# A change to a kernel

A Trainium2 kernel in Tile for eight cores. Each change is traced through the code before it is run; then its result is given, and at the end why.

## The inputs

From the reference program:

~~~python
kernel_name = 'mk_decoder_preln_d1_seqx_r8_06e241'
~~~

The reference program's inputs, by name, type and shape, before any split over the cores:

~~~text
x: bfloat16 [32, 64, 256]
ctx_1024: bfloat16 [32, 64, 128]
L0_attn_Wq: bfloat16 [256, 2048]
L0_attn_Wk: bfloat16 [256, 2048]
L0_attn_Wv: bfloat16 [256, 2048]
L0_attn_Ww: bfloat16 [256, 2048]
L0_attn_cq: bfloat16 [2048, 4]
L0_attn_ck: bfloat16 [2048, 4]
L0_attn_cv: bfloat16 [2048, 4]
L0_attn_Wf1: bfloat16 [256, 128]
L0_attn_Wf2: bfloat16 [128, 2048]
L0_attn_Wb: bfloat16 [256, 16]
L0_attn_Wg1: bfloat16 [256, 128]
L0_attn_Wg2: bfloat16 [128, 2048]
L0_attn_bg2: bfloat16 [2048]
L0_attn_norm_w: bfloat16 [128]
L0_attn_Wo: bfloat16 [2048, 256]
L0_xattn_Wq: bfloat16 [256, 2048]
L0_xattn_Wk: bfloat16 [128, 2048]
L0_xattn_Wv: bfloat16 [128, 2048]
L0_xattn_Wo: bfloat16 [2048, 256]
L0_xattn_gq: bfloat16 [128]
L0_xattn_gk: bfloat16 [128]
L0_ffn_gate_w: bfloat16 [8, 256]
L0_ffn_expert_w: bfloat16 [8, 256, 256]
L0_ffn_expert_b: bfloat16 [8, 256]
~~~

## The kernel

This version passes the check below.

~~~python
from contextlib import ExitStack
import ml_dtypes
import numpy as np
from concourse import mybir
import concourse.bass as bass
from concourse.kernels.custom_comms.mesh import tile_mesh_allgather_device
BF = mybir.dt.bfloat16
F16 = mybir.dt.float16
F32 = mybir.dt.float32
F32R = mybir.dt.float32r
U16 = mybir.dt.uint16
ACT = mybir.ActivationFunctionType
ALU = mybir.AluOpType
AX = mybir.AxisListType
CAP = 1.0e30
SCALE = 128 ** -0.5
def input_shard_spec():
    c = ("core_a", "core_b", "hbm")
    return {"x": (c, None, None), "ctx_1024": (c, None, None)}
def _consts():
    idx = np.arange(128)
    b, s = idx // 64, idx % 64
    ch = s // 32
    same = (b[:, None] == b[None, :]) & (ch[:, None] == ch[None, :])
    ident = np.eye(128)
    m1 = np.where(same, np.where(idx[:, None] <= idx[None, :], 0.5, -0.5), 0.0)
    rb, rh, rs = idx // 64, (idx % 64) // 32, idx % 32
    base = np.where(
        b[:, None] == rb[None, :],
        np.where(s[:, None] >= 32, -0.5, np.where(s[:, None] > rs[None, :], -1.0, 0.0)),
        0.0,
    )
    sel = (b[:, None] == rb[None, :]) & (s[:, None] == rs[None, :])
    mask1 = (same & (idx[:, None] <= idx[None, :])) * 1.0
    ch_, cb_ = idx // 64, (idx % 64) // 32
    mask2 = ((rh[:, None] == ch_[None, :]) & (rb[:, None] == cb_[None, :])) * 1.0
    a = (rh[None, :] == 0) * 1.0
    cat = np.concatenate(
        [ident, m1, base * a, base * (1 - a), sel * a, sel * (1 - a), np.ones((128, 128))], axis=1
    ).astype(ml_dtypes.bfloat16)
    f = np.concatenate([np.eye(128), mask1 * SCALE, mask2 * SCALE], axis=1).astype(np.float32)
    pm = np.concatenate([np.tile(mask1, (1, 4)), np.tile(mask2, (1, 2))], axis=1).astype(np.uint16)
    return cat, pm, f
def kernel(tc, ins, outs):
    nc = tc.nc
    V, S, G, T = nc.vector, nc.scalar, nc.gpsimd, nc.tensor
    out = outs[0]
    cat, pm, fc = _consts()
    cat_d = nc.inline_tensor(cat, name="kc_cat")
    pm_d = nc.inline_tensor(pm, name="kc_pm")
    fc_d = nc.inline_tensor(fc, name="kc_f")
    with ExitStack() as st:
        cp = st.enter_context(tc.tile_pool(name="const", bufs=1))
        wp = st.enter_context(tc.tile_pool(name="work", bufs=2))
        psA = st.enter_context(tc.tile_pool(name="psA", bufs=2, space=bass.MemoryType.PSUM))
        psB = st.enter_context(tc.tile_pool(name="psB", bufs=2, space=bass.MemoryType.PSUM))
        psC = st.enter_context(tc.tile_pool(name="psC", bufs=3, space=bass.MemoryType.PSUM))
        ps2 = st.enter_context(tc.tile_pool(name="ps2", bufs=1, space=bass.MemoryType.PSUM))
        def mkpt(pool, tag):
            def f(name, dt=F32):
                n = 512 if dt in (F32, F32R) else 1024
                return pool.tile([128, n], dt, tag=tag, name=name + tag)
            return f
        ptA, ptB, ptC = mkpt(psA, "A"), mkpt(psB, "B"), mkpt(psC, "C")
        pts = (ptA, ptB)
        def merge(*gens):
            gens = list(gens)
            while gens:
                for g in list(gens):
                    try:
                        next(g)
                    except StopIteration:
                        gens.remove(g)
                yield
        def run(*gens):
            gens = [list(g) if isinstance(g, tuple) else [g, 1] for g in gens]
            while gens:
                for g in list(gens):
                    for _ in range(g[1]):
                        try:
                            next(g[0])
                        except StopIteration:
                            gens.remove(g)
                            break
        def P(shape, dt, name, tag=None):
            return cp.tile(shape, dt, name=name, tag=tag or name)
        def W(shape, dt, name, tag=None):
            return wp.tile(shape, dt, name=name, tag=tag or name)
        def W3(shape, dt, name, tag=None):
            return wp.tile(shape, dt, name=name, tag=tag or name, bufs=2)
        def W4(shape, dt, name):
            return wp.tile(shape, dt, name=name, tag=name, bufs=3)
        last_ln = [None]
        last_T = {}
        def act(o, i, f, **kw):
            ins_ = S.activation(o, i, f, **kw)
            if f in (ACT.Exp, ACT.Tanh, ACT.Silu):
                tc.add_manual_dep(ins_.ins, last_ln[0].ins.name,
                                  mybir.DependencyInfo(mybir.DependencyClass.NoSync, mybir.DependencyReason.DATA), reason="table order")
            if f == ACT.Silu:
                last_ln[0] = ins_
            return ins_
        mhalf = P([128, 8], F32, "mhalf")
        G.memset(mhalf[:], -0.5)
        S.preload_act_table_set("softplus")
        xs = P([128, 2, 256], BF, "xs")
        nc.sync.dma_start(out=xs[:], in_=ins["x"][:, :, :].rearrange("b s d -> (b s) d").rearrange("(a p) d -> p a d", p=128))
        cst = P([128, 896], BF, "cst")
        nc.scalar.dma_start(out=cst[:], in_=cat_d[:, :])
        ident, m1, m2a, m2b, sela, selb, ones = [cst[:, i * 128:(i + 1) * 128] for i in range(7)]
        def ld2(key, n, name):
            t = P([128, 2, n], BF, name)
            nc.sync.dma_start(out=t[:], in_=ins[key][:, :].rearrange("(a p) n -> p a n", p=128))
            return t
        wf1 = ld2("L0_attn_Wf1", 128, "wf1")
        wf2 = W([128, 2048], BF, "wf2", "ex")
        nc.sync.dma_start(out=wf2[:], in_=ins["L0_attn_Wf2"][:, :])
        cr = W([16, 3, 512], BF, "cr", "E")
        for i, k in enumerate(("cv", "ck", "cq")):
            nc.scalar.dma_start(out=cr[:, i, :], in_=ins["L0_attn_" + k][:, :].rearrange("(h p) i -> h (p i)", p=128))
        br = P([16, 128], BF, "br")
        nc.scalar.dma_start(out=br[:], in_=ins["L0_attn_bg2"][:].rearrange("(h p) -> h p", p=128))
        wq = [{k: W([128, 2, 512], BF, "W" + k) for k in "wkqv"} for _ in range(4)]
        def loadW(r):
            for k in "wkqv":
                nc.sync.dma_start(out=wq[r][k][:], in_=ins["L0_attn_W" + k][:, r * 512:(r + 1) * 512].rearrange("(a p) n -> p a n", p=128))
        wg1 = ld2("L0_attn_Wg1", 128, "wg1")
        wb = ld2("L0_attn_Wb", 16, "wb")
        loadW(0)
        cx = P([128, 2, 128], BF, "cx")
        nc.sync.dma_start(out=cx[:], in_=ins["ctx_1024"][:, :, :].rearrange("b s d -> (b s) d").rearrange("(a p) d -> p a d", p=128))
        xwkv = P([128, 2, 2048], BF, "xwkv")
        nc.sync.dma_start(out=xwkv[:, 0], in_=ins["L0_xattn_Wk"][:, :])
        wg2 = [W([128, 512], BF, "wg2") for _ in range(4)]
        def loadg(r):
            nc.sync.dma_start(out=wg2[r][:], in_=ins["L0_attn_Wg2"][:, r * 512:(r + 1) * 512])
        loadg(0)
        fcs = P([128, 384], F32, "fcs")
        nc.sync.dma_start(out=fcs[:], in_=fc_d[:, :])
        eyef, mk1, mk2 = fcs[:, 0:128], fcs[:, 128:256], fcs[:, 256:384]
        vr = P([3, 128], BF, "vr")
        for i, k in enumerate(("L0_attn_norm_w", "L0_xattn_gq", "L0_xattn_gk")):
            nc.sync.dma_start(out=vr[i:i + 1, :], in_=ins[k][:].rearrange("(a p) -> a p", a=1))
        pmk = P([128, 768], U16, "pmk")
        nc.sync.dma_start(out=pmk[:], in_=pm_d[:, :])
        loadW(1)
        loadg(1)
        wo = P([128, 16, 256], BF, "wo")
        nc.sync.dma_start(out=wo[:], in_=ins["L0_attn_Wo"][:, :].rearrange("(h p) n -> p h n", p=128))
        xwk, xwv = xwkv[:, 0], xwkv[:, 1]
        xwq = [W([128, 2, 512], BF, "xwq", "W" + k) for k in "wkqv"]
        raw = P([128, 2, 16, 128], F16, "raw")
        l = P([128, 2, 2048], F16, "l")
        xwo = P([128, 16, 256], BF, "xwo", "l")
        eb = P([8, 256], BF, "eb")
        gw8 = P([8, 256], BF, "gw8")
        def late_loads(r):
            if r == 1:
                nc.sync.dma_start(out=xwkv[:, 1], in_=ins["L0_xattn_Wv"][:, :])
                nc.sync.dma_start(out=eb[:], in_=ins["L0_ffn_expert_b"][:, :])
                nc.sync.dma_start(out=gw8[:], in_=ins["L0_ffn_gate_w"][:, :])
            if r in (1, 2):
                loadW(r + 1)
                loadg(r + 1)
            if r == 3:
                for c in range(4):
                    nc.sync.dma_start(out=xwq[c][:], in_=ins["L0_xattn_Wq"][:, c * 512:(c + 1) * 512].rearrange("(a p) n -> p a n", p=128))
        one = P([128, 1], F32, "one")
        V.memset(one[:], 1.0)
        def layernorm(src, dst, a, tag):
            s6 = W([128, 6], F32, "s6" + tag)
            mv = W([128, 2], F32, "mv" + tag)
            V.bn_stats(s6[:], src)
            V.bn_aggr(mv[:], s6[:])
            V.tensor_scalar(mv[:, 1:2], mv[:, 1:2], 1e-5, None, op0=ALU.add)
            yield
            G.tensor_tensor(mv[:, 1:2], mv[:, 1:2], mhalf[:, 0:1], op=ALU.pow)
            V.tensor_scalar(dst, src, mv[:, 0:1], mv[:, 1:2], op0=ALU.subtract, op1=ALU.mult)
        def keep_warm(src, n):
            p = ptC("warm")
            for _ in range(n):
                T.matmul(p[:], id16[:], src, start=True, stop=True)
        def transpose_tok(hn, d, a):
            p = pts[a]("ptr", F16)
            for k in range(2):
                T.transpose(p[:, k * 128:(k + 1) * 128], hn[:, k * 128:(k + 1) * 128], id16[:])
            V.tensor_copy(d[:, :, a * 128:(a + 1) * 128], p[:, 0:256].rearrange("p (k t) -> p k t", k=2))
        id16 = P([128, 128], F16, "id16")
        V.tensor_copy(id16[:], ident)
        hT = P([128, 2, 256], F16, "hT")
        def ln1(a):
            hn = W([128, 256], F16, "hn")
            yield from layernorm(xs[:, a, :], hn[:], a, "1")
            transpose_tok(hn, hT, a)
        for _ in merge(ln1(0), ln1(1)):
            pass
        def rank1(w, name):
            p = ptC("pr" + name)
            for k in range(2):
                T.matmul(p[:, 0:256], w[:, k, :], hT[:, k, :], start=(k == 0), stop=(k == 1))
            d = P([128, 256], F16, name)
            V.tensor_copy(d[:], p[:, 0:256])
            return d
        f1T = rank1(wf1, "f1T")
        for c in range(4):
            for a in range(2):
                sl = slice(c * 512, (c + 1) * 512)
                p = pts[a]("pz")
                T.matmul(p[:], f1T[:, a * 128:(a + 1) * 128], wf2[:, sl], start=True, stop=True)
                last_ln[0] = S.activation(l[:, a, sl], p[:], ACT.Softplus, scale=-1.0)
        cw = {}
        for i, k in enumerate(("cv", "ck", "cq")):
            p = ptC("pcw", BF)
            v = cr[:, i, :].rearrange("h (p i) -> h i p", i=4)
            for j in range(4):
                T.transpose(p[:, j * 16:(j + 1) * 16], v[:, j, :], ident[0:16, 0:16])
            cw[k] = P([128, 16, 4], BF, "cw" + k)
            V.tensor_scalar(cw[k][:], p[:, 0:64].rearrange("p (i h) -> p h i", i=4), 0.5, None, op0=ALU.mult)
        pv_ = ptC("pvec", BF)
        T.transpose(pv_[:, 0:16], br[:], ident[0:16, 0:16])
        T.transpose(pv_[:, 16:19], vr[:], ident[0:3, 0:3])
        bgh = P([128, 16], F32, "bgh")
        V.tensor_scalar(bgh[:], pv_[:, 0:16], 0.5, None, op0=ALU.mult)
        nrm = P([128, 4], F32, "nrm")
        V.tensor_copy(nrm[:, 0:3], pv_[:, 16:19])
        V.tensor_scalar(nrm[:, 3:4], nrm[:, 1:2], nrm[:, 2:3], SCALE, op0=ALU.mult, op1=ALU.mult)
        nw, gqk = nrm[:, 0:1], nrm[:, 3:4]
        g1T = rank1(wg1, "g1T")
        pb = ptC("pb")
        for a in range(2):
            for k in range(2):
                T.matmul(pb[:, a * 16:(a + 1) * 16], hT[:, k, a * 128:(a + 1) * 128], wb[:, k, :], start=(k == 0), stop=(k == 1))
        beta = P([128, 2, 16], F32, "beta")
        bv = beta[:].rearrange("p a h -> p (a h)")
        act(bv, pb[:, 0:32], ACT.Tanh, scale=0.5)
        V.tensor_scalar(bv, bv, 0.5, 0.5, op0=ALU.mult, op1=ALU.add)
        pads = []
        for i in range(4):
            t = P([128, 2, 4, 68], F16, f"pad{i}")
            V.memset(t[:], 0.0)
            pads.append(t)
        npad = [0]
        c1 = P([128, 2, 16], F32, "c1")
        c1b = P([128, 2, 16], F16, "c1b")
        c2 = P([128, 2, 8], F32, "c2")
        rd = {}
        CW = {"w": "cv", "v": "cv", "q": "cq", "k": "ck"}
        def conv_round(r):
            qk = {k: W3([128, 4, 256], F16, "c" + k) for k in "wkqv"}
            gT = W3([128, 4, 256], F16, "gT")
            sub = {k: W3([128, 2, 4, 2, 32], F16, "sub" + k) for k in "wkv"}
            tk = {k: (W3([128, 4, 2, 128], F16, "t" + k), W3([128, 2, 2, 128], F16, "u" + k)) for k in "wv"}
            rd[r] = (qk, gT, sub, tk)
            hs = slice(r * 4, r * 4 + 4)
            rn = W([128, 2, 4], F32, "rn")
            diags = {}
            def mkdiag(hp, k):
                h0 = r * 4 + hp * 2
                d = diags[hp, k] = W([128, 8, 128], BF, "dg" + k)
                G.affine_select(
                    d[:], cw[k][:, h0:h0 + 2, :].rearrange("p h i -> p (h i)").unsqueeze(2).to_broadcast([128, 8, 128]),
                    pattern=[[0, 8], [-1, 128]], compare_op=ALU.is_equal, fill=0.0, base=0, channel_multiplier=1)
            def proj(hp, k):
                p = ptC("pp")
                for j in range(2):
                    for kk in range(2):
                        T.matmul(p[:, j * 256:(j + 1) * 256], wq[r][k][:, kk, (hp * 2 + j) * 128:(hp * 2 + j + 1) * 128], hT[:, kk, :],
                                 start=(kk == 0), stop=(kk == 1))
                pad = pads[npad[0] % 4]
                npad[0] += 1
                src = p[:].rearrange("p (j b t) -> p j b t", j=2, b=4)
                if r == 0 or k == "q":
                    V.tensor_copy(pad[:, :, :, 4:68], src)
                else:
                    S.activation(pad[:, :, :, 4:68], src, ACT.Copy)
                return pad
            def taps(hp, k, pad):
                pc = ptC("pc")
                for j in range(2):
                    for i in range(4):
                        T.matmul(pc[:, j * 256:(j + 1) * 256], diags[hp, CW[k]][:, j * 4 + i, :], pad[:, j, :, 1 + i:65 + i],
                                 start=(i == 0), stop=(i == 3))
                qv = qk[k][:, hp * 2:hp * 2 + 2, :].rearrange("p h t -> p (h t)")
                if r == 0:
                    act(qv, pc[:], ACT.Silu, scale=2.0)
                else:
                    th = W([128, 512], F32, "th")
                    act(th[:], pc[:], ACT.Tanh)
                    V.scalar_tensor_tensor(qv, th[:], 1.0, pc[:], op0=ALU.add, op1=ALU.mult)
                if k in sub:
                    G.tensor_copy(sub[k][:, hp], qk[k][:, hp * 2:hp * 2 + 2, :].rearrange("p j (b t) -> p b j t", b=4)[:, :, :, 0:32])
                if k in tk:
                    nc.sync.dma_start_transpose(tk[k][0][:, hp * 2:hp * 2 + 2].rearrange("p j a c -> p (j a) c"),
                                                qk[k][:, hp * 2:hp * 2 + 2, :].rearrange("p j t -> p (j t)"))
                    nc.sync.dma_start_transpose(tk[k][1][:, hp], sub[k][:, hp].rearrange("p b j t -> p (b j t)"))
            def ssq(hp):
                w2 = W([128, 2, 256], BF, "w2")
                V.tensor_tensor(w2[:], qk["w"][:, hp * 2:hp * 2 + 2, :], qk["w"][:, hp * 2:hp * 2 + 2, :], op=ALU.mult)
                pss = ptC("pss")
                for a in range(2):
                    for j in range(2):
                        c = a * 2 + j
                        T.matmul(pss[:, c:c + 1], w2[:, j, a * 128:(a + 1) * 128], ones[:, 0:1], start=True, stop=True)
                V.tensor_scalar(rn[:, :, hp * 2:hp * 2 + 2], pss[:, 0:4].rearrange("p (a j) -> p a j", a=2), 1e-6, None, op0=ALU.add)
            def gate(hp):
                p = ptC("pg")
                for j in range(2):
                    T.matmul(p[:, j * 256:(j + 1) * 256], wg2[r][:, (hp * 2 + j) * 128:(hp * 2 + j + 1) * 128], g1T[:], start=True, stop=True)
                for j in range(2):
                    h = r * 4 + hp * 2 + j
                    act(gT[:, hp * 2 + j, :], p[:, j * 256:(j + 1) * 256], ACT.Tanh, scale=0.5, bias=bgh[:, h:h + 1])
                gv = gT[:, hp * 2:hp * 2 + 2, :].rearrange("p h t -> p (h t)")
                G.tensor_scalar(gv, gv, 0.5, 0.5, op0=ALU.mult, op1=ALU.add)
            units = [(hp, k) for hp in range(2) for k in "wkqv"]
            prev = None
            for n, (hp, k) in enumerate(units):
                if k == "w":
                    for kk in ("cv", "ck", "cq"):
                        mkdiag(hp, kk)
                pad = proj(hp, k)
                if prev is not None:
                    taps(*prev)
                    if prev[1] == "k":
                        ssq(prev[0])
                prev = (hp, k, pad)
                if n == 1:
                    late_loads(r)
                yield
            taps(*prev)
            yield
            rv = rn[:].rearrange("p a h -> p (a h)")
            G.tensor_tensor(rv, rv, mhalf[:, 0:8], op=ALU.pow)
            G.tensor_tensor(c1[:, :, hs], rn[:], beta[:, :, hs], op=ALU.mult)
            G.tensor_copy(c1b[:, :, hs], c1[:, :, hs])
            gate(0)
            yield
            pc2 = ptC("pc2")
            cpair = c1b[:, :, hs].rearrange("p a (g j) -> p a g j", j=2)
            T.matmul(pc2[:, 0:4], sela, cpair[:, :, :, 0], start=True, stop=False)
            T.matmul(pc2[:, 0:4], selb, cpair[:, :, :, 1], start=False, stop=True)
            V.tensor_copy(c2[:, :, r * 2:r * 2 + 2], pc2[:, 0:4].rearrange("p (a g) -> p a g", a=2))
            gate(1)
            yield
        zp = []
        for i in range(2):
            a2 = P([128, 4, 128], F32R, f"a2m{i}")
            r2 = P([128, 4, 128], F16, f"r2m{i}")
            r1 = P([128, 4, 128], F16, f"r1m{i}")
            V.memset(a2[:].bitcast(F32), 0.0)
            V.memset(r2[:], 0.0)
            V.memset(r1[:], 0.0)
            zp.append((a2, r2, r1))
        mk2x = P([128, 4, 2, 32], F32, "mk2x")
        for g in range(2):
            V.tensor_copy(mk2x[:, 2 * g:2 * g + 2], mk2.rearrange("p (j b t) -> p j b t", j=2, b=2))
        acc1 = ps2.tile([128, 2, 256], F32, name="acc1", tag="acc")
        for a in range(2):
            T.matmul(acc1[:, a, :], ident, xs[:, a, :], start=(a == 0), stop=(a == 1), skip_group_check=True)
        nz = [0]
        def half2(ap):
            return ap.rearrange("p g (b t) -> p g b t", b=2)[:, :, :, 32:64]
        def attn_group(r, a):
            qk, gT, sub, tk = rd[r]
            pt = pts[a]
            h0 = r * 4
            hs = slice(h0, h0 + 4)
            sl = slice(h0 * 128, (h0 + 4) * 128)
            tok = slice(a * 128, (a + 1) * 128)
            a2m, r2m, r1m = zp[a]
            def pair0(k, g):
                return sub[k][:, g, 2 * a:2 * a + 2].rearrange("p b j t -> p (b j t)")
            lh = l[:, a, sl].rearrange("p (g j m) -> p g j m", g=2, j=2)
            px = pt("px")
            T.matmul(px[:], m1, l[:, a, sl], start=True, stop=True)
            px2 = pt("px2")
            T.matmul(px2[:, 0:256], m2a, lh[:, :, 0, :], start=True, stop=False)
            T.matmul(px2[:, 0:256], m2b, lh[:, :, 1, :], start=False, stop=True)
            yield
            for g in range(2):
                T.matmul(px2[:, 256 + g * 128:384 + g * 128], pair0("k", g), half2(qk["q"][:, 2 * g:2 * g + 2, tok]), start=True, stop=True,
                         skip_group_check=True)
            pA = pt("pA")
            for h in range(4):
                T.matmul(pA[:, h * 128:(h + 1) * 128], qk["k"][:, h, tok], qk["q"][:, h, tok], start=True, stop=True)
            A1 = W([128, 512], F32R, "A1")
            V.tensor_tensor(A1[:].rearrange("p (h t) -> p h t", h=4), pA[:].rearrange("p (h t) -> p h t", h=4),
                            mk1.unsqueeze(1).to_broadcast([128, 4, 128]), op=ALU.mult)
            V.tensor_tensor(half2(a2m[:]), px2[:, 256:512].rearrange("p (g b t) -> p g b t", g=4, b=2),
                            mk2x[:], op=ALU.mult)
            ex = W([128, 2, 512], F32, "ex")
            act(ex[:, 0, :], px[:], ACT.Exp)
            ex2 = W([128, 256], F32, "ex2")
            act(ex2[:], px2[:, 0:256], ACT.Exp)
            act(ex[:, 1, :], px[:], ACT.Exp, scale=-1.0)
            G.tensor_scalar(ex[:, 1, :], ex[:, 1, :], CAP, None, op0=ALU.min)
            yield
            E = W([128, 768], F32R, "E")
            V.tensor_scalar(ex[:, 0, :], ex[:, 0, :], CAP, None, op0=ALU.min)
            for h in range(4):
                V.scalar_tensor_tensor(E[:, h * 128:(h + 1) * 128], ex[:, 0, h * 128:(h + 1) * 128], c1[:, a, h0 + h:h0 + h + 1],
                                       tk["w"][0][:, h, a], op0=ALU.mult, op1=ALU.mult)
            for g in range(2):
                V.scalar_tensor_tensor(E[:, 512 + g * 128:640 + g * 128], ex2[:, g * 128:(g + 1) * 128], c2[:, a, r * 2 + g:r * 2 + g + 1],
                                       tk["w"][1][:, g, a], op0=ALU.mult, op1=ALU.mult)
            yield
            pS = pt("pS")
            for h in range(4):
                o = pS[:, h * 128:(h + 1) * 128]
                T.matmul(o, A1[:, h * 128:(h + 1) * 128], E[:, h * 128:(h + 1) * 128], start=True, stop=False)
                T.matmul(o, a2m[:, h, :], E[:, 512 + (h // 2) * 128:640 + (h // 2) * 128], start=False, stop=True)
            sc = W([128, 4, 128], F32, "sc")
            mx = W([128, 4], F32, "mx")
            for h in range(4):
                V.tensor_tensor_reduce(sc[:, h, :], ex[:, 1, h * 128:(h + 1) * 128], pS[:, h * 128:(h + 1) * 128], 1.0, -3.0e38,
                                       ALU.mult, ALU.max, mx[:, h:h + 1])
            yield
            V.tensor_scalar(mx[:], mx[:], -1.0, None, op0=ALU.mult)
            sm = W([128, 4], F32, "sm")
            aw = W([128, 4, 128], F16, "aw")
            for h in range(4):
                act(aw[:, h, :], sc[:, h, :], ACT.Exp, bias=mx[:, h:h + 1], accum_out=sm[:, h:h + 1])
            yield
            ET = W([128, 768], F32R, "ET")
            for lo, hi in ((0, 512), (512, 768)):
                pET = pt("pET")
                for c in range(lo, hi, 128):
                    T.transpose(pET[:, c - lo:c - lo + 128], E[:, c:c + 128].bitcast(F32), eyef)
                S.activation(ET[:, lo:hi], pET[:, 0:hi - lo], ACT.Copy)
            yield
            Pt = W([128, 512], F32R, "Pt")
            V.tensor_tensor(Pt[:], ex[:, 1, :], aw[:].rearrange("p h t -> p (h t)"), op=ALU.mult)
            pPT = pt("pPT")
            for h in range(4):
                T.transpose(pPT[:, h * 128:(h + 1) * 128], Pt[:, h * 128:(h + 1) * 128].bitcast(F32), eyef)
            PT = W([128, 4, 128], F32R, "PT")
            S.activation(PT[:].rearrange("p h t -> p (h t)"), pPT[:], ACT.Copy)
            yield
            pR = pt("pR")
            for h in range(4):
                T.matmul(pR[:, h * 128:(h + 1) * 128], ET[:, h * 128:(h + 1) * 128], PT[:, h, :], start=True, stop=True)
            pR2 = pt("pR2")
            for g in range(2):
                T.matmul(pR2[:, g * 128:(g + 1) * 128], ET[:, 512 + g * 128:640 + g * 128], half2(PT[:, 2 * g:2 * g + 2, :]), start=True, stop=True)
            V.copy_predicated(r1m[:].rearrange("p h t -> p (h t)"), pmk[:, 0:512], pR[:])
            V.tensor_tensor(half2(r2m[:]), pR2[:, 0:256].rearrange("p (g b t) -> p g b t", g=4, b=2),
                            pmk[:, 512:768].rearrange("p (g b t) -> p g b t", g=4, b=2), op=ALU.mult)
            yield
            pO = pt("pO")
            for h in range(4):
                o = pO[:, h * 128:(h + 1) * 128]
                T.matmul(o, r1m[:, h, :], tk["v"][0][:, h, a], start=True, stop=False)
                T.matmul(o, r2m[:, h, :], tk["v"][1][:, h // 2, a], start=False, stop=True)
            ss = W([128, 8], F32, "ss")
            for h in range(4):
                S.activation(W([128, 128], BF, "sqj")[:], pO[:, h * 128:(h + 1) * 128], ACT.Square, accum_out=ss[:, h:h + 1])
            yield
            G.tensor_tensor(ss[:, 4:8], sm[:], sm[:], op=ALU.mult)
            G.tensor_scalar(ss[:, 4:8], ss[:, 4:8], 1e-5, None, op0=ALU.mult)
            V.scalar_tensor_tensor(ss[:, 0:4], ss[:, 0:4], 1.0 / 128, ss[:, 4:8], op0=ALU.mult, op1=ALU.add)
            G.tensor_tensor(ss[:, 0:4], ss[:, 0:4], mhalf[:, 0:4], op=ALU.pow)
            og = W([128, 4, 128], F16, "og")
            V.tensor_tensor(og[:], pO[:].rearrange("p (h d) -> p h d", h=4), ss[:, 0:4].unsqueeze(2).to_broadcast([128, 4, 128]), op=ALU.mult)
            yield
            pOT = pt("pOT", F16)
            for h in range(4):
                T.transpose(pOT[:, h * 128:(h + 1) * 128], og[:, h, :], id16[:])
            oT = last_T["o"] = W([128, 4, 128], F16, "oT")
            V.scalar_tensor_tensor(oT[:], pOT[:, 0:512].rearrange("p (h t) -> p h t", h=4), nw, gT[:, :, tok], op0=ALU.mult, op1=ALU.mult)
            for h in range(4):
                T.matmul(acc1[:, a, :], oT[:, h, :], wo[:, h0 + h, :], start=False, stop=(r == 3 and h == 3),
                         skip_group_check=True)
        kx = P([128, 16, 256], F16, "kx")
        vT = P([128, 16, 256], F16, "vT", "vx")
        cT = P([128, 256], BF, "cT")
        kr = P([128, 2, 16], F32, "kr")
        def key_sums():
            pcx = ptB("pcx", BF)
            for a in range(2):
                T.transpose(pcx[:, a * 128:(a + 1) * 128], cx[:, a, :], ident)
            V.tensor_copy(cT[:], pcx[:, 0:256])
            for c in range(4):
                for a in range(2):
                    p = ptB("pkx")
                    T.matmul(p[:], cT[:, a * 128:(a + 1) * 128], xwk[:, c * 512:(c + 1) * 512], start=True, stop=True)
                    S.activation(raw[:, a, c * 4:c * 4 + 4].rearrange("p h d -> p (h d)"), p[:], ACT.Copy)
                    for h in range(c * 4, c * 4 + 4):
                        V.tensor_tensor_reduce(W([128, 128], BF, "kj")[:], raw[:, a, h], raw[:, a, h], 1.0 / 128, 1e-5, ALU.mult, ALU.add, kr[:, a, h:h + 1])
                    if c % 2:
                        krs = kr[:, a, (c - 1) * 4:(c + 1) * 4]
                        G.tensor_tensor(krs, krs, mhalf[:, 0:8], op=ALU.pow)
                    yield
        def keys():
            for c in range(4):
                for a in range(2):
                    kn = raw[:, a, c * 4:c * 4 + 4]
                    V.tensor_tensor(kn, kn, kr[:, a, c * 4:c * 4 + 4].unsqueeze(2).to_broadcast([128, 4, 128]), op=ALU.mult)
                    pk = ptC("pkT", F16)
                    for h in range(4):
                        T.transpose(pk[:, h * 128:(h + 1) * 128], kn[:, h, :], id16[:])
                    S.activation(kx[:, c * 4:c * 4 + 4, a * 128:(a + 1) * 128], pk[:, 0:512].rearrange("p (h t) -> p h t", h=4), ACT.Copy, scale=gqk)
                    if a:
                        yield
        gwT = P([128, 2, 8], F32, "gwT")
        def values():
            pgw = ptC("pgw", BF)
            for k in range(2):
                T.transpose(pgw[:, k * 8:(k + 1) * 8], gw8[:, k * 128:(k + 1) * 128], ident[0:8, 0:8])
            V.tensor_copy(gwT[:].rearrange("p k e -> p (k e)"), pgw[:, 0:16])
            for h in range(0, 16, 2):
                p = ptC("pvT")
                for j in range(2):
                    T.matmul(p[:, j * 256:(j + 1) * 256], xwv[:, (h + j) * 128:(h + j + 1) * 128], cT[:], start=True, stop=True)
                S.activation(vT[:, h:h + 2, :].rearrange("p h s -> p (h s)"), p[:], ACT.Copy)
                if h % 4:
                    yield
        vw = []
        def value_out():
            nc.sync.dma_start(out=xwo[:], in_=ins["L0_xattn_Wo"][:, :].rearrange("(h p) n -> p h n", p=128))
            tags = ["dgcv", "dgck", "dgcq"] * 2 + ["Wk", "Wv"]
            for half in range(2):
                for b in range(4):
                    t = W([128, 4, 256], F16, "vw", tags[half * 4 + b])
                    vw.append(t)
                    for g in range(0, 4, 2):
                        p = ptC("pvw")
                        for i in range(2):
                            for j in range(2):
                                h = (half * 4 + g + i) * 2 + j
                                T.matmul(p[64 * j:64 * j + 64, i * 256:(i + 1) * 256], vT[:, h, b * 64:(b + 1) * 64], xwo[:, h, :], start=True, stop=True)
                        o = t[:, g:g + 2, :].rearrange("p g n -> p (g n)")
                        if g:
                            V.tensor_copy(o, p[:])
                        else:
                            S.activation(o, p[:], ACT.Copy)
                    if b % 2:
                        yield
        ew = P([128, 8, 2, 256], BF, "ew", "xwkv")
        def load_late():
            nc.sync.dma_start(out=ew[:], in_=ins["L0_ffn_expert_w"][:, :, :].rearrange("e (a p) n -> p e a n", p=128))
            yield
        h2T = [P([128, 2, 128], F16, f"h2T{a}") for a in range(2)]
        qx = [None, None]
        rq = P([128, 2, 16], F32, "rq")
        def ln2(a):
            hn2 = W([128, 256], F16, "hn2", "hn")
            yield from layernorm(acc1[:, a, :], hn2[:], a, "2")
            p = pts[a]("ptr2", F16)
            for k in range(2):
                T.transpose(p[:, k * 128:(k + 1) * 128], hn2[:, k * 128:(k + 1) * 128], id16[:])
            V.tensor_copy(h2T[a][:], p[:, 0:256].rearrange("p (k t) -> p k t", k=2))
            yield
        def qx_half(hh, a):
            h0 = hh * 8
            q2s = []
            for hq in range(2):
                p = ptC("pqx")
                for j in range(4):
                    h = h0 + hq * 4 + j
                    for k in range(2):
                        T.matmul(p[:, j * 128:(j + 1) * 128], xwq[h // 4][:, k, (h % 4) * 128:(h % 4) * 128 + 128], h2T[a][:, k, :], start=(k == 0), stop=(k == 1))
                qv = qx[a][:, h0 + hq * 4:h0 + hq * 4 + 4, :]
                S.activation(qv.rearrange("p h t -> p (h t)"), p[:], ACT.Copy)
                q2 = W([128, 4, 128], BF, "q2", "sq")
                if hh:
                    S.activation(q2[:].rearrange("p h t -> p (h t)"), p[:], ACT.Square)
                else:
                    V.tensor_tensor(q2[:], qv, qv, op=ALU.mult)
                q2s.append(q2)
                yield
            pq1 = pts[a]("pq1")
            for c in range(8):
                T.matmul(pq1[:, c:c + 1], q2s[c // 4][:, c % 4, :], ones[:, 0:1], start=True, stop=True)
            rqs = rq[:, a, h0:h0 + 8]
            V.tensor_scalar(rqs, pq1[:, 0:8], 1.0 / 128, 1e-5, op0=ALU.mult, op1=ALU.add)
            G.tensor_tensor(rqs, rqs, mhalf[:, 0:8], op=ALU.pow)
            yield
        def xunit(hh, a):
            h0 = hh * 8
            pt = pts[a] if hh == 0 else ptC
            p = pt("psx")
            for b in range(2):
                for h in range(8):
                    T.matmul(p[64 * b:64 * b + 64, h * 64:(h + 1) * 64], qx[a][:, h0 + h, b * 64:b * 64 + 64],
                             kx[:, h0 + h, (2 * a + b) * 64:(2 * a + b) * 64 + 64], start=True, stop=True)
            pv3 = p[:].rearrange("p (h s) -> p h s", h=8)
            mx = W4([128, 8], F32, "mxx")
            V.tensor_reduce(mx[:], pv3, axis=AX.X, op=ALU.max)
            yield
            rqs = rq[:, a, h0:h0 + 8]
            ax = W3([128, 8, 64], F16, "ax", "ck")
            sm = W4([128, 8], F32, "smx")
            if hh == 0 or a == 0:
                s3 = W3([128, 8, 64], F32, "s3", "cw")
                V.tensor_tensor(s3[:], pv3, mx[:].unsqueeze(2).to_broadcast([128, 8, 64]), op=ALU.subtract)
                V.tensor_tensor(s3[:], s3[:], rqs.unsqueeze(2).to_broadcast([128, 8, 64]), op=ALU.mult)
                act(ax[:], s3[:], ACT.Exp)
                yield
                V.tensor_reduce(sm[:], ax[:], axis=AX.X, op=ALU.add)
            else:
                G.tensor_tensor(mx[:], mx[:], rqs, op=ALU.mult)
                G.tensor_scalar(mx[:], mx[:], -1.0, None, op0=ALU.mult)
                for h in range(8):
                    act(ax[:, h, :], pv3[:, h, :], ACT.Exp, scale=rqs[:, h:h + 1], bias=mx[:, h:h + 1], accum_out=sm[:, h:h + 1])
                yield
            V.reciprocal(sm[:], sm[:])
            V.tensor_tensor(ax[:], ax[:], sm[:].unsqueeze(2).to_broadcast([128, 8, 64]), op=ALU.mult)
            yield
            pT = pt("pxT", F16)
            for g in range(4):
                T.transpose(pT[:, g * 128:(g + 1) * 128], ax[:, 2 * g:2 * g + 2, :].rearrange("p h s -> p (h s)"), id16[:])
            aT = W3([128, 4, 128], F16, "aT", "cq")
            V.tensor_copy(aT[:].rearrange("p g t -> p (g t)"), pT[:, 0:512])
            last_T["x"] = aT
            yield from until("vw")
            yield
            for g in range(4):
                for b in range(2):
                    T.matmul(acc1[64 * b:64 * b + 64, a, :], aT[:, g, b * 64:(b + 1) * 64], vw[hh * 4 + 2 * a + b][:, g, :], start=False, stop=(hh == 1 and g == 3),
                             skip_group_check=True)
        def chain(*gens):
            for g in gens:
                yield from g
        def until(*keys):
            while not done.issuperset(keys):
                yield
        def mark(key, gen, later=0):
            while True:
                if later:
                    with tc.high_priority(offset=-later):
                        more = next(gen, done)
                else:
                    more = next(gen, done)
                if more is done:
                    break
                yield
            done.add(key)
        done = set()
        def xstream(a):
            qx[a] = W([128, 16, 128], F16, "qx", "ex")
            yield from ln2(a)
            yield from qx_half(0, a)
            yield from until("keys")
            yield from merge(xunit(0, a), chain(qx_half(1, a), xunit(1, a)))
        h3T = P([128, 2, 2, 128], F16, "h3T")
        fin = [P([128, 256], BF, "fin%d" % a) for a in range(2)]
        def ffn(a):
            pt = pts[a]
            h3 = W([128, 256], F32, "h3", "A1")
            yield from layernorm(acc1[:, a, :], h3[:], a, "3")
            yield
            p = pt("p3")
            for k in range(2):
                T.transpose(p[:, k * 128:(k + 1) * 128], h3[:, k * 128:(k + 1) * 128], eyef)
            h3f = W([128, 2, 128], F32, "h3f", "PT")
            V.tensor_copy(h3f[:].rearrange("p k t -> p (k t)"), p[:, 0:256])
            S.activation(h3T[:, a].rearrange("p k t -> p (k t)"), p[:, 0:256], ACT.Copy)
            pl = pt("pl")[:, 0:8]
            for k in range(2):
                T.matmul(pl, h3f[:, k, :], gwT[:, k, :], start=(k == 0), stop=(k == 1))
            pys_ = []
            def py():
                pys = (pt if len(pys_) == 3 or (a and len(pys_) == 1) else ptC)("py")
                e2 = len(pys_)
                for k in range(2):
                    T.matmul(pys[:], h3T[:, a, k, :], ew[:, 2 * e2:2 * e2 + 2, k, :], start=(k == 0), stop=(k == 1))
                pys_.append(pys)
            if a == 0:
                yield
                yield
            py()
            py()
            for e2 in range(4):
                yield
                if e2 and e2 < 3:
                    py()
                pys = pys_[e2]
                if e2 == 0:
                    m8 = W([128, 8], F32, "m8")
                    V.max(m8[:], pl)
                    hm = W([128, 1], F32, "hm")
                    V.tensor_scalar(hm[:], m8[:, 0:1], m8[:, 1:2], -0.5, op0=ALU.add, op1=ALU.mult)
                    tg = W([128, 8], F32, "tg")
                    act(tg[:], pl, ACT.Tanh, bias=hm[:])
                    gt = W([128, 8], F32, "gt")
                    V.tensor_scalar(gt[:], pl, m8[:, 1:2], 0.5, op0=ALU.is_ge, op1=ALU.mult)
                    V.scalar_tensor_tensor(gt[:], tg[:], 1.0, gt[:], op0=ALU.add, op1=ALU.mult)
                for j in range(2):
                    e = e2 * 2 + j
                    ye = wp.tile([128, 256], F16, name="ye", tag="ye", bufs=4)
                    if (e2 + a) % 2:
                        V.tensor_scalar(ye[:], pys[:, j * 256:(j + 1) * 256], gt[:, e:e + 1], None, op0=ALU.mult)
                    else:
                        S.activation(ye[:], pys[:, j * 256:(j + 1) * 256], ACT.Copy, scale=gt[:, e:e + 1])
                    T.matmul(acc1[:, a, :], id16[:], ye[:], start=False, stop=False, skip_group_check=True)
                if e2 == 1:
                    pgt = pt("pgt")[:, 0:128]
                    T.transpose(pgt[0:8, :], gt[:], eyef)
                    gtT = W([8, 128], F16, "gtT")
                    V.tensor_copy(gtT[:], pgt[0:8, :])
                    T.matmul(acc1[:, a, :], gtT[:], eb[:], start=False, stop=False, skip_group_check=True)
            yield
            S.activation(fin[a][:], acc1[:, a, :], ACT.Copy)
        run(conv_round(0), mark("sums", key_sums(), 100))
        def stream(a):
            for r in range(4):
                yield from until(*(["conv%d" % r] if r else []))
                yield from attn_group(r, a)
            done.add(("attn", a))
            yield from until(("attn", 0), ("attn", 1))
            if a:
                keep_warm(last_T["o"][:].rearrange("p h t -> p (h t)"), 5)
            yield from xstream(a)
            done.add(("x", a))
            yield from until(("x", 0), ("x", 1))
            if a:
                keep_warm(last_T["x"][:].rearrange("p h t -> p (h t)"), 5)
            yield from ffn(a)
        run(stream(0), stream(1),
            chain(*[mark("conv%d" % r, conv_round(r)) for r in range(1, 4)], mark("keys", keys(), 150), mark("values", values(), 150), load_late(), mark("vw", value_out(), 150)))
        of = out[:, :, :].rearrange("b s d -> (b s) d").rearrange("(r a p) d -> a p r d", a=2, p=128)
        for a in (1, 0):
            every = P([128, 8, 256], BF, "every%d" % a, ("kx", "vx")[a])
            tile_mesh_allgather_device(tc, every[:], fin[a][:], "R p f -> S p R f", replica_groups=[list(range(8))], stream="gather%d" % a)
            nc.sync.dma_start(out=of[a], in_=every[:])
~~~

## The check

Each version is built for the chip and then run in the instruction-level simulator with its race detector on. The run must end, and the outputs must be finite and agree with the reference within bounds. A version can fail by a data race, a semaphore race, a deadlock, NaN or inf, wrong values, a read of memory that it has not written, or a refusal by the build. The simulator fills memory that was never written with NaN and refuses most reads of bytes that still belong to an earlier tile. Tile gives a tile its slot at its first write; tiles of one tag take their slots in the order in which the code first writes them, while other ready work may be reordered; a deadlock over slots is found when the kernel is built. The race detector takes semaphore waits and drains, with what follows from them, as order. Queue order serves between TensorE's matmuls and transposes, except in the row-tile case below; on another engine it does not order a compute instruction's write after an earlier compute instruction's read, whatever the distance. It also counts as data races, when nothing orders them, two engines on one PSUM bank and 32-partition quadrant, reads included; two matmuls from different row tiles of one tiling mode into one bank and quadrant; and two Pool instructions in which different Q7 cores both read or both write the same 16 partitions, the cores being counted from each operand's start partition. A wait on an engine's compute instruction covers its earlier compute instructions. Most reads of SBUF or PSUM bytes last written under another tensor's name are refused, padding included.

## Change 1, to the kernel above

~~~diff
--- before.py
+++ after.py
@@ -129,8 +129,9 @@
         loadW(0)
         cx = P([128, 2, 128], BF, "cx")
         nc.sync.dma_start(out=cx[:], in_=ins["ctx_1024"][:, :, :].rearrange("b s d -> (b s) d").rearrange("(a p) d -> p a d", p=128))
-        xwkv = P([128, 2, 2048], BF, "xwkv")
-        nc.sync.dma_start(out=xwkv[:, 0], in_=ins["L0_xattn_Wk"][:, :])
+        xwk = P([128, 2048], BF, "xwk")
+        xwv = P([128, 2048], BF, "xwv")
+        nc.sync.dma_start(out=xwk[:], in_=ins["L0_xattn_Wk"][:, :])
         wg2 = [W([128, 512], BF, "wg2") for _ in range(4)]
         def loadg(r):
             nc.sync.dma_start(out=wg2[r][:], in_=ins["L0_attn_Wg2"][:, r * 512:(r + 1) * 512])
@@ -147,16 +148,17 @@
         loadg(1)
         wo = P([128, 16, 256], BF, "wo")
         nc.sync.dma_start(out=wo[:], in_=ins["L0_attn_Wo"][:, :].rearrange("(h p) n -> p h n", p=128))
-        xwk, xwv = xwkv[:, 0], xwkv[:, 1]
+        nc.sync.dma_start(out=xwv[:], in_=ins["L0_xattn_Wv"][:, :])
         xwq = [W([128, 2, 512], BF, "xwq", "W" + k) for k in "wkqv"]
         raw = P([128, 2, 16, 128], F16, "raw")
         l = P([128, 2, 2048], F16, "l")
-        xwo = P([128, 16, 256], BF, "xwo", "l")
+        xwo = [P([128, 8, 256], BF, "xwo%d" % i, ("xwk", None)[i]) for i in range(2)]
         eb = P([8, 256], BF, "eb")
         gw8 = P([8, 256], BF, "gw8")
         def late_loads(r):
             if r == 1:
-                nc.sync.dma_start(out=xwkv[:, 1], in_=ins["L0_xattn_Wv"][:, :])
+                for i in range(2):
+                    nc.sync.dma_start(out=xwo[i][:], in_=ins["L0_xattn_Wo"][i * 1024:(i + 1) * 1024, :].rearrange("(h p) n -> p h n", p=128))
                 nc.sync.dma_start(out=eb[:], in_=ins["L0_ffn_expert_b"][:, :])
                 nc.sync.dma_start(out=gw8[:], in_=ins["L0_ffn_gate_w"][:, :])
             if r in (1, 2):
@@ -515,7 +517,6 @@
                     yield
         vw = []
         def value_out():
-            nc.sync.dma_start(out=xwo[:], in_=ins["L0_xattn_Wo"][:, :].rearrange("(h p) n -> p h n", p=128))
             tags = ["dgcv", "dgck", "dgcq"] * 2 + ["Wk", "Wv"]
             for half in range(2):
                 for b in range(4):
@@ -526,7 +527,7 @@
                         for i in range(2):
                             for j in range(2):
                                 h = (half * 4 + g + i) * 2 + j
-                                T.matmul(p[64 * j:64 * j + 64, i * 256:(i + 1) * 256], vT[:, h, b * 64:(b + 1) * 64], xwo[:, h, :], start=True, stop=True)
+                                T.matmul(p[64 * j:64 * j + 64, i * 256:(i + 1) * 256], vT[:, h, b * 64:(b + 1) * 64], xwo[h // 8][:, h % 8, :], start=True, stop=True)
                         o = t[:, g:g + 2, :].rearrange("p g n -> p (g n)")
                         if g:
                             V.tensor_copy(o, p[:])
@@ -534,7 +535,7 @@
                             S.activation(o, p[:], ACT.Copy)
                     if b % 2:
                         yield
-        ew = P([128, 8, 2, 256], BF, "ew", "xwkv")
+        ew = P([128, 8, 2, 256], BF, "ew", "l")
         def load_late():
             nc.sync.dma_start(out=ew[:], in_=ins["L0_ffn_expert_w"][:, :, :].rearrange("e (a p) n -> p e a n", p=128))
             yield
@@ -716,7 +717,8 @@
                 keep_warm(last_T["x"][:].rearrange("p h t -> p (h t)"), 5)
             yield from ffn(a)
         run(stream(0), stream(1),
-            chain(*[mark("conv%d" % r, conv_round(r)) for r in range(1, 4)], mark("keys", keys(), 150), mark("values", values(), 150), load_late(), mark("vw", value_out(), 150)))
+            chain(merge(mark("conv1", conv_round(1)), mark("values", values(), 100)), mark("conv2", conv_round(2)), mark("conv3", conv_round(3)),
+                  mark("keys", keys(), 150), mark("vw", value_out(), 150), load_late()))
         of = out[:, :, :].rearrange("b s d -> (b s) d").rearrange("(r a p) d -> a p r d", a=2, p=128)
         for a in (1, 0):
             every = P([128, 8, 256], BF, "every%d" % a, ("kx", "vx")[a])
~~~

### Trace

1. The diff, hunk by hunk.
- Hunk 1 replaces `xwkv` [128,2,2048] by two const tiles, `xwk` and `xwv`, 4096 B per partition each. The `Wk` load now writes `xwk[:]`.
- Hunk 2 loads `xwv` early on the sync queue, after `wo`. `xwo` becomes two halves of 4096 B: `xwo0` under tag "xwk", `xwo1` under its own name. `late_loads(1)` now loads both halves in place of `Wv`. The `eb` and `gw8` loads stay there.
- Hunk 3 removes the `xwo` load from `value_out`.
- Hunk 4 indexes `xwo[h // 8][:, h % 8, :]`.
- Hunk 5 moves `ew` from tag "xwkv" to tag "l".
- Hunk 6 merges `values()` with `conv_round(1)`, at offset 100, and puts `load_late()` after `value_out()`.

2. Space. Gone is a slot of 8192 B; new are 3 x 4096 B, so the growth is 4096 B.
- Large const tiles before the change: `xs` 1024, `cst` 1792, `wf1`, `wg1` and `cx` 1536, `br` and `vr` 512, `wb` 64, `xwkv` 8192, `fcs` 1536, `pmk` 1536, `wo` 8192, `raw` 8192, `l` 8192, `eb` and `gw8` 1024, `hT` 1024, `id16` 256, `f1T` and `g1T` 1024, `cw*` 384, pads 4352, `zp` 8192, `mk2x` 1024, `kx` and `vx` 16384, `cT` 512, `h2T`, `h3T` and `fin` 3072. That is 78016 B, near 79000 B with the small ones.
- Work tags, one slot each: `ex` 4096, `E` 3072, `W*` 8192, `wg2` 1024, `c*` 8192, `gT` 2048, `sub*` 3072, `t*`/`u*` 6144, `dg*` 6144, `th` 2048, `w2` 1024, `A1` 2048, `ex2` 1024, `sc` 2048, `aw` 1024, `ET` 3072, `Pt` and `PT` 4096, `og` and `oT` 2048, `sqj` and `kj` 512, `sq` 1024, `hn` 512, `gtT` 256. That is 62720 B, near 63200 B with small ones, doubled 126400 B, plus 2048 B for `ye`.
- The total is about 207500 B, and 211600 B after the change. The Trainium skill's SBUF page leaves about 208 KiB, 212992 B, usable. The sum fits narrowly; rounding of small tiles leaves some doubt, not a finding.

3. Does `xwo0` overwrite `xwk` while `key_sums` still reads it? The reads `xwk[:, c * 512:(c + 1) * 512]`, c = 0..3, are all traced in `run(conv_round(0), mark("sums", key_sums(), 100))`, which exhausts both generators. The first write of `xwo0` is in `late_loads(1)`, traced afterwards. The slot under tag "xwk" has one buffer, so the DMA waits on the release that depends on all eight matmuls. `key_sums` needs nothing loaded by that DMA or later on the sync queue (`cx` and `Wk` were issued early), so there is no cycle.

4. Are the halves of `xwo` shaped and indexed correctly? `i * 1024:(i + 1) * 1024` gives rows of heads 0..7 and 8..15; `(h p)` with p = 128 gives 8 x 256. In `value_out`, h = (half*4 + g + i)*2 + j: the first trip gives h = 0, so half 0, row 0; half = 1, g = 0 gives h = 8, so tile 1, row 0; the last is h = 15, so tile 1, row 7. Every index has its bytes, and the halves are written in `conv_round(1)`, well before "vw".

5. Tag "l" for `ew`. `l` is 2*2048*2 = 8192 B and `ew` 8*2*256*2 = 8192 B. The last reads of `l` are `px` and `px2` at the start of `attn_group(3, a)`, which wait only for "conv3". They do not depend on `ew`, so the load just waits for them. The slot is sound.

6. Is `ew` written in the trace before `ffn` reads it, now that `load_late()` follows "vw"? When `value_out` is exhausted, `mark` runs `done.add(key)` and returns, and `chain` enters `load_late` within the same `next`. The DMA is therefore traced before either stream sees "vw" in `done`. Both streams must then finish `xunit` before `py()`. The writer comes first.

7. The operands of the moved `values()`. `xwv` is written in the preamble, `cT` in `key_sums`, and `vT` has its own slot "vx". Its PSUM tiles are `ptC` tiles evacuated by V or S inside the same step. The fourth operand is `gw8`, read on the very first step: `T.transpose(pgw[:, k * 8:(k + 1) * 8], gw8[:, k * 128:(k + 1) * 128], ident[0:8, 0:8])`.

8. Who writes `gw8`, and when is it traced? The only writer is `nc.sync.dma_start(out=gw8[:], in_=ins["L0_ffn_gate_w"][:, :])` under `if r == 1` in `late_loads`. `conv_round(0)` calls `late_loads(0)`, which loads nothing. `conv_round(1)` calls `late_loads(1)` only at `if n == 1:`, just before its second `yield`.

Run by hand, `merge` calls `next` on conv1 first:
- conv1, first `next`: n = 0, `mkdiag` three times, `proj(0, "w")`, no taps, `n == 1` false, `yield`.
- values, first `next`: two transposes of `gw8`, copy to `gwT`, then h = 0 and h = 2, `yield`.
- conv1, second `next`: n = 1, `late_loads(1)`, and here the DMA into `gw8`.

The two transposes thus precede the load by one turn.

9. Can priority put it right? `mark("values", values(), 100)` wraps the step in `tc.high_priority(offset=-later)`, which moves the scheduling priority. Dependencies come from the traced access order: the load is the later access, so it is ordered after the transposes as a write after a read, not before them. Formerly `values()` followed conv3 and keys in the chain, so the load was traced long before. No other write to `gw8` exists in the printed code.

10. Forecast. The fault in step 8 lies on every schedule: `gw8` is read while nothing has ever been written under that name. NaN in `gwT`, and then in the gate logits, would be only a consequence; the unwritten read is met first. The narrow space sum of step 2 is the only rival and appears to fit. The slot moves, the `xwo` split and the `ew` move hold. The version is expected to fail by a read of memory never written.

Verdict before the run: it reads memory that it has not written, or goes out of bounds (chance of passing: 4 in 100).

### Result

The version produced NaN or inf.

~~~text
concourse.bass_interp.WorkerFailure: Worker process crashed during simulation: 1 (exit code 1), 2 (exit code 1), 3 (exit code 1), 4 (exit code 1), 5 (exit code 1), 6 (exit code 1), 7 (exit code 1), 8 (exit code 1)
Worker 1 raised bass_rust.NonfiniteError: pgwC_663 has 2048 nan elements, 100%
(The other workers' errors are in this exception's `raised`, and on stderr.)
~~~

## Trying a fix

Step 8 names the fault: `gw8` is transposed before its only load is traced. In the message, `pgwC` is tile `pgw` from `ptC`; its 2048 NaN elements are 128 partitions times the 16 columns that the two transposes write.

~~~diff
--- before.py
+++ after.py
@@ -156,4 +156,5 @@
         eb = P([8, 256], BF, "eb")
         gw8 = P([8, 256], BF, "gw8")
+        nc.sync.dma_start(out=gw8[:], in_=ins["L0_ffn_gate_w"][:, :])
         def late_loads(r):
             if r == 1:
@@ -161,5 +162,4 @@
                     nc.sync.dma_start(out=xwo[i][:], in_=ins["L0_xattn_Wo"][i * 1024:(i + 1) * 1024, :].rearrange("(h p) n -> p h n", p=128))
                 nc.sync.dma_start(out=eb[:], in_=ins["L0_ffn_expert_b"][:, :])
-                nc.sync.dma_start(out=gw8[:], in_=ins["L0_ffn_gate_w"][:, :])
             if r in (1, 2):
                 loadW(r + 1)
~~~

The load of `gw8` is now traced in the preamble, so both transposes wait for it. It needs no slot of another tile and adds no bytes. `eb` is first read in `ffn`, long after `late_loads(1)`. The build already accepted the space and the slots, and `ew` is traced after the last reads of `l`. What remains is a fault that the early NaN hid, or a changed schedule; neither is visible in the code. Chance of passing: 88 in 100.

The patched version passed the check.

The run confirms that tracing the load of `gw8` in the preamble closes the fault, and no second one shows; the patched version was not run on a chip. The patch cures the fault and keeps `values()` merged with `conv_round(1)`. It gives up only the place of one small load beside that of `eb`. Loading `gw8` in `late_loads(0)`, which `conv_round(0)` calls, would also put the write first.

## Why change 1 failed

The rule comes from Tile's tracking of access history: a read traced before its tile's only write cannot receive that write. Before the change, the place of `values()` in the chain, after conv3 and keys, protected these lines.

On a chip (not run) the harm would be real: `gwT`, written only here, would hold whatever bytes lay in that slot, and `ffn` computes its gate logits from it.

The trace in hindsight. Step 8 decided it and holds. Step 10 is false in "the unwritten read is met first": the run reported no refused read, but NaN in `pgwC_663`, so its last sentence and the verdict name the wrong class of failure. The space sums recount to 78016 and 62720, and the growth to 4096 B. The open doubt there is settled: the failing version was built and simulated, and the patched version keeps the same tiles. No second fault was claimed, and the passing run shows none.

To carry over. When a generator is moved earlier or merged with another, list every tile it reads, turn by turn, and check that the write of each is traced before that turn; a priority offset does not turn a read traced before the load into one after it.
